# A change to a kernel

A Trainium2 kernel in Tile. Each change is traced through the code before it is run; then its result is given, and at the end why.

## The inputs

The reference program's inputs, by name, type and shape:

~~~text
x: float32 [16, 256, 512]
ctx_1024: float32 [16, 256, 512]
g_xattn: float32 [1]
g_ffn: float32 [1]
L0_xattn_Wq: float32 [512, 512]
L0_xattn_Wkv: float32 [512, 1024]
L0_ffn_gate_w: float32 [512, 8]
L0_ffn_gate_b: float32 [8]
L0_ffn_w1: float32 [8, 512, 512]
L0_ffn_b1: float32 [8, 512]
L0_ffn_w2: float32 [8, 512, 512]
L0_ffn_b2: float32 [8, 512]
L0_ffn_w3: float32 [8, 512, 512]
L0_ffn_b3: float32 [8, 512]
~~~

## The kernel

This version passes the check below. Parts that the changes do not touch are left out, as marked.

~~~python
from contextlib import ExitStack
import concourse.bass as bass
import concourse.tile as tile
from concourse import mybir
from concourse.masks import make_identity
from concourse._compat import with_exitstack
F32 = mybir.dt.float32
I32 = mybir.dt.int32
SP = mybir.EngineType.SP
PE = mybir.EngineType.PE
ACT = mybir.EngineType.Activation
DVE = mybir.EngineType.DVE
POOL = mybir.EngineType.Pool
AF = mybir.ActivationFunctionType
ALU = mybir.AluOpType
AX = mybir.AxisListType
PSUM = bass.MemoryType.PSUM
DRAM = bass.MemoryType.DRAM
P = 128
LN_EPS = 1e-5
@with_exitstack
def flamingo_gated_layer(
    ctx: ExitStack,
    tc: tile.TileContext,
    x: bass.AP,
    x_t: bass.AP,
    context_t: bass.AP,
    g_xattn: bass.AP,
    g_ffn: bass.AP,
    wq_t: bass.AP,
    wk_t: bass.AP,
    wv: bass.AP,
    gate_w: bass.AP,
    gate_b: bass.AP,
    w1: bass.AP,
    w2: bass.AP,
    w3: bass.AP,
    b_all: bass.AP,
    out: bass.AP,
):
    nc = tc.nc
    B, S, D = x.shape
    E = gate_w.shape[1]
    NT = B * S
    NC = D // P
    G = 512
    NG = NT // G
    TG = G // P
# ... lines 49 to 55 stand in the diff
    K = 2
# ... lines 57 to 65 stand in the diff
    x_f = x.flatten_outer_dims()
    x_ct = x_t.rearrange("(c p) n -> p c n", p=P)
    c_ct = context_t.rearrange("(c p) n -> p c n", p=P)
    o_f = out.flatten_outer_dims()
    const = ctx.enter_context(tc.tile_pool(name="const", bufs=1))
    resid = ctx.enter_context(tc.tile_pool(name="resid", bufs=1))
    stat = ctx.enter_context(tc.tile_pool(name="stat", bufs=3))
    dram = ctx.enter_context(tc.tile_pool(name="dram", bufs=1, space=DRAM))
    xg = [resid.tile([P, TG, D], F32, tag=f"x{g}", name=f"x{g}") for g in range(NG)]
    def load_value(src, low, high, why, behind=None):
        loads, values = nc.values_load_multi_w_load_instructions(
            src, engines=[SP], min_val=low, max_val=high,
            skip_runtime_bounds_check_because=why, bass_reorder=False,
        )
        if behind is not None:
            for ins in loads:
                tc.add_manual_dep(
                    ins.ins, behind.ins.name,
                    mybir.DependencyInfo(
                        mybir.DependencyClass.NoSync, mybir.DependencyReason.DATA
                    ),
                    reason="registers are few",
                )
        return values[0]
    def load_on_all(src, low, high, why):
        _, values = nc.values_load_multi_w_load_instructions(
            src, engines=[PE, DVE, ACT, POOL, SP], min_val=low, max_val=high,
            skip_runtime_bounds_check_because=why, bass_reorder=False,
        )
        return values[0]
    def load_x(g):
        nc.sync.dma_start(
            xg[g], x_f[g * G : (g + 1) * G, :].rearrange("(t p) d -> p t d", p=P)
        )
    ident = const.tile([P, P], F32, name="ident")
    make_identity(nc, ident)
    neg_half = const.tile([P, TG], F32, name="neg_half")
    nc.gpsimd.memset(neg_half, -0.5)
    rank = const.tile([P, 1, E], F32, name="rank")
    for e in range(E):
        nc.gpsimd.memset(rank[:, :, e : e + 1], float(E - e))
    ones = const.tile([P, P], F32, name="ones")
    nc.gpsimd.memset(ones, 1.0)
    before = const.tile([P, P], F32, name="before")
# ... lines 110 to 114 left out
    first = const.tile([P, E], F32, name="first")
    nc.gpsimd.iota(
        first, [[CAP, E]], base=0, channel_multiplier=0, allow_small_or_imprecise_dtypes=True
    )
    nc.vector.tensor_copy(head, first)
    g_raw = const.tile([P, 2], F32, name="g_raw")
    nc.scalar.dma_start(g_raw[:, 0:1], g_xattn.partition_broadcast(P))
    nc.scalar.dma_start(g_raw[:, 1:2], g_ffn.partition_broadcast(P))
    gate = const.tile([P, 2], F32, name="gate")
    nc.scalar.activation(gate, g_raw, AF.Tanh)
    EP = P // TG
    gw = const.tile([P, NC, EP], F32, name="gw")
    nc.gpsimd.memset(gw, 0.0)
    nc.scalar.dma_start(gw[:, :, :E], gate_w.rearrange("(c p) e -> p c e", p=P))
    gb = const.tile([BG * EP, 1], F32, name="gb")
    nc.gpsimd.memset(gb, 0.0)
    for b in range(BG):
        nc.scalar.dma_start(gb[b * EP : b * EP + E, :], gate_b.unsqueeze(1))
    picked = const.tile([P, NTT, EP], F32, name="picked")
    nc.gpsimd.memset(picked, 0.0)
    pickedT = const.tile([P, NG, P], F32, name="pickedT")
    vpart = const.tile([P, NC, NB], F32, name="vpart")
    pairs = const.tile([P, NTT, K, 2], I32, name="pairs")
    nc.gpsimd.iota(
        pairs[:, :, :, 0], [[P, NTT], [0, K]], base=0, channel_multiplier=1,
    )
# ... lines 141 to 146 stand in the diff
            st = stat.tile([P, 6], F32, tag="bn", name="bn")
            nc.vector.bn_stats(st, xg[g][:, t, :])
            nc.vector.bn_aggr(mv[:, t, :], st)
        return mv
    def deviations(mv, tag, times=1.0):
        veps = stat.tile([P, TG], F32, tag="veps", name="veps")
        nc.vector.tensor_scalar(veps, mv[:, :, 1], LN_EPS, times, ALU.add, ALU.mult)
        rstd = stat.tile([P, TG], F32, tag=f"rstd{tag}", name="rstd")
        nc.gpsimd.tensor_tensor(rstd, veps, neg_half, ALU.pow)
        return rstd
    gat = ctx.enter_context(tc.tile_pool(name="gat", bufs=1))
    tabs = ctx.enter_context(tc.tile_pool(name="tabs", bufs=1))
    none = gat.tile([P, ROWS // P, 2], I32, tag="xq", name="none")
    nc.gpsimd.memset(none[:, :, 0], NT)
    nc.gpsimd.memset(none[:, :, 1], 0)
    zeros = gat.tile([1, D], F32, tag="xnT", name="zeros")
    nc.gpsimd.memset(zeros, 0.0)
    def clear_lists():
        nc.sync.dma_start(lists.rearrange("(p r) k -> p r k", p=P), none)
        nc.sync.dma_start(tokens[NT:, :], zeros)
    rows1 = ctx.enter_context(tc.tile_pool(name="rows1", bufs=2))
# ... lines 168 to 174 stand in the diff
            )
            n0 = s.g * G + t * P
            nc.sync.dma_start(tokens[n0 : n0 + P, :], xn)
        s.xq = gat.tile([P, G // SQ, P], F32, tag="xq", name="xq")
        mine = tokens[s.g * G : (s.g + 1) * G, :]
        for q in range(4):
            nc.sync.dma_start(
                s.xq[q * SQ : (q + 1) * SQ],
# ... lines 183 to 189 stand in the diff
            out.rearrange("p c (t b) -> p t c b", b=SQ),
            quarters.rearrange("p t (c a) -> p t c a", a=SQ),
        )
    def logits(s):
        lp = ps_t.tile([P, S], F32, tag="pt", name="pt")
        for c in range(NC):
            for b in range(BG):
                nc.tensor.matmul(
                    lp[b * EP : (b + 1) * EP, :], gw[:, c, :],
                    s.xnT[:, c, b * S : (b + 1) * S],
# ... lines 200 to 207 stand in the diff
        nc.scalar.activation(pr, pr, AF.Exp, bias=nmax, accum_out=tot)
# ... lines 209 to 223 stand in the diff
        )
        shape = [P, TG, E]
        rank_bc = rank.broadcast_to(shape)
        left, s.hots = probs, []
        mine = pairs[:, s.g * TG : (s.g + 1) * TG, :, :].bitcast(F32)
        for i in range(K):
            top = mine[:, :, i, 1:2]
            nc.vector.tensor_reduce(top, left, AX.X, ALU.max)
            key = stat.tile(shape, F32, tag="key", name="key")
            nc.vector.tensor_tensor(key, left, top.broadcast_to(shape), ALU.is_equal)
            nc.vector.tensor_tensor(key, key, rank_bc, ALU.mult)
            best = stat.tile([P, TG, 1], F32, tag="best", name="best")
            nc.vector.tensor_reduce(best, key, AX.X, ALU.max)
            hot = stat.tile(shape, F32, tag=f"hot{i}", name=f"hot{i}")
            nc.vector.tensor_tensor(hot, rank_bc, best.broadcast_to(shape), ALU.is_equal)
            s.hots.append(hot)
            if i + 1 < K:
                left = stat.tile(shape, F32, tag="left", name="left")
# ... lines 242 to 254 stand in the diff
            nc.vector.tensor_tensor(head, cps[:, 1, t, :], head, ALU.add)
        for i in range(K):
            nc.vector.tensor_tensor(s.hots[i], s.hots[i], slot, ALU.mult)
            row = stat.tile([P, TG, 1], F32, tag=f"row{i}", name=f"row{i}")
            nc.vector.tensor_reduce(row, s.hots[i], AX.X, ALU.add)
            idx = stat.tile([P, TG], I32, tag=f"idx{i}", name=f"idx{i}")
            nc.vector.tensor_copy(idx, row.rearrange("p t o -> p (t o)"))
            for t in range(TG):
                at = bass.IndirectOffsetOnAxis(ap=idx[:, t : t + 1], axis=0)
                ins = nc.gpsimd.indirect_dma_start(
# ... lines 265 to 271 stand in the diff
    steps = tabs.tile([P, 1, NS], F32, name="steps")
    nc.gpsimd.iota(
        steps, [[0, 1], [SB, NS]], base=0, channel_multiplier=0,
        allow_small_or_imprecise_dtypes=True,
    )
    number = tabs.tile([P, NB, 1], F32, name="number")
    nc.gpsimd.iota(
        number, [[1, NB], [0, 1]], base=0, channel_multiplier=0,
        allow_small_or_imprecise_dtypes=True,
    )
    own = tabs.tile([P, NB, E], F32, name="own")
    table = tabs.tile([1, 2, NB], I32, name="table")
    def tabulate(begin, b0, n, whole):
        size = tabs.tile([P, E, 1], F32, tag="size", name="size")
        nc.vector.tensor_tensor(size, head.unsqueeze(2), begin.unsqueeze(2), ALU.subtract)
        if whole:
            nc.vector.tensor_scalar(size, size, float(1 - SB), None, ALU.add)
        shape = [P, E, NS]
        more = tabs.tile(shape, F32, tag="more", name="more")
        nc.vector.tensor_tensor(
            more, size.broadcast_to(shape), steps.broadcast_to(shape), ALU.is_gt
        )
        blocks = tabs.tile([P, E, 1], F32, tag="blocks", name="blocks")
        nc.vector.tensor_reduce(blocks, more, AX.X, ALU.add)
        until = tabs.tile([P, E + 1], F32, tag="until", name="until")
        nc.vector.memset(until, 0.0)
        for e in range(E):
            nc.vector.tensor_tensor(
                until[:, e + 1 : e + 2], until[:, e : e + 1], blocks[:, e, :], ALU.add
            )
        past = tabs.tile([P, NB, E + 1], F32, tag="past", name="past")[:, :n, :]
        shape = [P, n, E + 1]
        nc.vector.tensor_tensor(
            past, number[:, :n, :].broadcast_to(shape),
            until.unsqueeze(1).broadcast_to(shape), ALU.is_ge,
        )
        mine = own[:, b0 : b0 + n, :]
        nc.vector.tensor_tensor(mine, past[:, :, :E], past[:, :, 1:], ALU.subtract)
        shape = [P, n, E]
        base = tabs.tile([P, 1, E], F32, tag="base", name="base")
        nc.vector.scalar_tensor_tensor(
            base[:, 0, :], until[:, :E], -float(SB), begin, ALU.mult, ALU.add
        )
        nc.vector.tensor_scalar(base, base, -float(ZROW), None, ALU.add)
        at = tabs.tile([P, NB, E], F32, tag="at", name="at")[:, :n, :]
        nc.vector.scalar_tensor_tensor(
            at, number[:, :n, :].broadcast_to(shape), float(SB), base.broadcast_to(shape),
            ALU.mult, ALU.add,
        )
        nc.vector.tensor_tensor(at, at, mine, ALU.mult)
        place = tabs.tile([P, 2, NB, 1], F32, tag="place", name="place")[:, :, :n, :]
        nc.vector.tensor_reduce(place[:, 0], at, AX.X, ALU.add)
        nc.vector.tensor_scalar(place[:, 0], place[:, 0], float(ZROW), None, ALU.add)
        nc.vector.scalar_tensor_tensor(
            at, rank.broadcast_to(shape), -1.0, mine, ALU.mult, ALU.mult
        )
        nc.vector.tensor_reduce(place[:, 1], at, AX.X, ALU.add)
        nc.vector.tensor_scalar(
            place[:, 1], place[:, 1], float(E), float(E - 1), ALU.add, ALU.min
        )
        nc.vector.tensor_copy(
# ... lines 333 to 353 stand in the diff
        return load_value(
            table[:, 0, b : b + 1], 0, ZROW, "an entry of a list, or ZROW", behind
        )
# ... lines 357 to 420 stand in the diff
            return src.rearrange("(c p) o -> p c o", p=P)
        def projections():
            for c in range(NC):
                nc.sync.dma_start(wq_sb[:, c, :], weight(wq_t)[:, c, :])
                nc.sync.dma_start(wk_sb[:, c, :], weight(wk_t)[:, c, :])
        def inputs(g):
            xT = xTs[g % 2]
            nc.sync.dma_start(xT, x_ct[:, :, g * G : (g + 1) * G])
            ctxT = ctxTs[g % 2]
            nc.sync.dma_start(ctxT, c_ct[:, :, g * G : (g + 1) * G])
            load_x(g)
            return xT, ctxT
        def merge():
            pss = [ps_m.tile([P, D], F32, tag="mm", name="mm") for _ in range(NC)]
            for c in range(NC):
                mean = stat.tile([P, 1], F32, tag="wmean", name="wmean")
                nc.vector.tensor_reduce(mean, wq_sb[:, c, :], AX.X, ALU.add)
                nc.vector.tensor_scalar(mean, mean, 1.0 / D, None, ALU.mult)
                nc.vector.tensor_scalar(
                    wq_sb[:, c, :], wq_sb[:, c, :], mean, None, ALU.subtract
                )
                for dc in range(NC):
                    nc.tensor.matmul(
                        pss[dc], wq_sb[:, c, dc * P : (dc + 1) * P], wk_sb[:, c, :],
                        start=(c == 0), stop=(c == NC - 1),
                    )
            for dc in range(NC):
                nc.scalar.copy(m_sb[:, dc, :], pss[dc])
        exps_out = [
            [dram.tile([S, S], F32, name=f"exps{i}{b}") for b in range(BG)] for i in range(2)
        ]
        class Group:
            pass
        def begin(g):
            s = Group()
            s.g = g
            s.xT, s.ctxT = inputs(g)
            return s
        def scales(s):
            s.scale = deviations(norms(s.g, "a"), "a", float(D))
        def query(s, oc):
            ps = ps_m.tile([P, G], F32, tag="mm", name="mm")
            for c in range(NC):
                nc.tensor.matmul(
                    ps, m_sb[:, c, oc * P : (oc + 1) * P], s.xT[:, c, :],
                    start=(c == 0), stop=(c == NC - 1),
                )
            nc.scalar.copy(qT[:, oc, :], ps)
        def scores(s, b):
            if b == 0:
                s.exps, s.coefs = [], []
            sc = ps_s.tile([P, ST, S], F32, tag="sc", name="sc")
            for t in range(ST):
                q0 = b * S + t * P
                for c in range(NC):
                    nc.tensor.matmul(
                        sc[:, t, :], qT[:, c, q0 : q0 + P],
# ... lines 478 to 483 left out
            own = s.scale[:, b * ST : (b + 1) * ST]
# ... lines 485 to 487 left out
            for t in range(ST):
                nc.scalar.activation(
                    ex[:, t, :].rearrange("p (q k a) -> p k q a", q=4, a=SQ),
                    sc[:, t, :].rearrange("p (k q a) -> p k q a", q=4, a=SQ), AF.Exp,
                    bias=nbias[:, t : t + 1], scale=own[:, t : t + 1],
                    accum_out=tot[:, t : t + 1],
# ... lines 494 to 496 left out
        def weigh(s):
            for b in range(BG):
# ... lines 499 to 501 left out
                nc.vector.tensor_scalar(coef, inv, gate[:, 0:1], None, ALU.mult)
                s.coefs[b] = coef
        def values(s, t):
            if t == 0:
                s.v = acts.tile([P, TG, D], F32, tag="v", name="v")
            ps = ps_m.tile([P, D], F32, tag="mm", name="mm")
            for c in range(NC):
                nc.tensor.matmul(
                    ps, s.ctxT[:, c, t * P : (t + 1) * P], wv_sb[:, c, :],
                    start=(c == 0), stop=(c == NC - 1),
                )
            nc.scalar.copy(s.v[:, t, :], ps)
        def send_exps(s, b):
# ... lines 515 to 518 left out
            eq = work.tile([P, S // SQ, S // 4], F32, tag="eq", name="eq")
            for q in range(4):
                nc.sync.dma_start(
                    eq[q * SQ : (q + 1) * SQ],
                    away[:, q * S // 4 : (q + 1) * S // 4].rearrange("(t p) k -> p t k", p=SQ),
                )
            s.eqs.append(eq)
        def turn_exps(s, b):
            eT = work.tile([P, ST, S], F32, tag="eT", name="eT")
            turn_quarters(eT, s.eqs[b])
            s.eT.append(eT)
        def mix(s):
            s.mv = stat.tile([P, TG, 2], F32, tag="mvb", name="mv")
            for t in range(TG):
                b, own = divmod(t, ST)
                ps = ps_m.tile([P, D], F32, tag="mm", name="mm")
                for k in range(ST):
                    nc.tensor.matmul(
                        ps, s.eT[b][:, k, own * P : (own + 1) * P], s.v[:, b * ST + k, :],
                        start=(k == 0), stop=(k == ST - 1),
                    )
                row = xg[s.g][:, t, :]
                nc.vector.scalar_tensor_tensor(
                    row, ps, s.coefs[b][:, own : own + 1], row, ALU.mult, ALU.add
                )
                st = stat.tile([P, 6], F32, tag="bn", name="bn")
                nc.vector.bn_stats(st, row)
                nc.vector.bn_aggr(s.mv[:, t, :], st)
            s.rstd = deviations(s.mv, "b")
        with tc.manual_schedule(engines={PE, ACT, DVE, SP}):
            projections()
            now = begin(0)
            nc.sync.dma_start(wv_sb, weight(wv))
            clear_lists()
            merge()
            scales(now)
            for oc in range(NC):
                query(now, oc)
            last, who, rows = None, {}, {}
# ... lines 558 to 567 stand in the diff
                send_exps(now, 1)
# ... lines 569 to 586 stand in the diff
                        lists_a.rearrange("(p r) k -> p r k", p=P),
                        lists.rearrange("(p r) k -> p r k", p=P),
                    )
# ... lines 590 to 596 stand in the diff
                normalise(now)
                scales(after)
                turn_rows(now)
                for oc in range(NC):
# ... lines 601 to 702 stand in the diff
            n = 1
            for d in shape:
                n *= d
            names = "abcd"[: len(shape)]
            used[i] += n
            return rooms[i][:, used[i] - n : used[i]].rearrange(
                f"p ({' '.join(names)}) -> p {' '.join(names)}", **dict(zip(names, shape))
            )
        def summed(parts, owners):
            n = parts.shape[2]
            shape = [P, NC, E, n]
            by = top(0, *shape[1:])
            nc.vector.tensor_tensor(
                by, parts.unsqueeze(2).broadcast_to(shape),
                owners.rearrange("p b e -> p e b").unsqueeze(1).broadcast_to(shape), ALU.mult,
            )
            total = top(1, NC, E)
            nc.vector.tensor_reduce(total, by, AX.X, ALU.add)
            return total
        most = summed(vpart[:, :, : NF - 1], own[:, : NF - 1, :])
        rest = summed(vpart[:, :, NF - 1 :], own[:, NF - 1 :, :])
        vT = top(1, NC, TG, EP)
        nc.gpsimd.memset(vT, 0.0)
        shape = [P, NC, TG, E]
        nc.vector.tensor_tensor(
# ... lines 728 to 734 stand in the diff
            )
        v_sb = top(1, D)
# ... lines 737 to 743 stand in the diff
                strip = slice(t * EP, (t + 1) * EP)
                nc.tensor.matmul(
                    ps, pickedT[strip, g, :], v_sb[strip, :], start=True, stop=True
# ... lines 747 to 755 stand in the diff
            queue.dma_start(
                o_f[g * G : (g + 1) * G, :].rearrange("(t p) d -> p t d", p=P), xg[g]
            )
_INS = [
    "x", "x_t", "ctx_t", "g_xattn", "g_ffn", "wq_t", "wk_t", "wv",
    "L0_ffn_gate_w", "L0_ffn_gate_b", "L0_ffn_w1", "L0_ffn_w2", "L0_ffn_w3", "b_all",
]
_OUT = (16, 256, 512)
def kernel(**inputs):
# ... lines 765 to 768 left out
    b_all = _np.stack([_np.asarray(inputs[f"L0_ffn_b{i}"]) for i in (1, 2, 3)], axis=1)
    b_all = b_all.reshape(b_all.shape[0], 3, -1, P).transpose(0, 3, 1, 2)
    inputs["b_all"] = b_all.reshape(b_all.shape[0], P, -1)
# ... lines 772 to 783 left out
    for name in _INS:
        a = _np.ascontiguousarray(inputs[name])
        arrays[f"in_{name}"] = a
        args.append(
            nc.dram_tensor(f"in_{name}", a.shape, mybir.dt.from_np(a.dtype), kind="ExternalInput").ap()
        )
    args.append(nc.dram_tensor("out_0", _OUT, F32, kind="ExternalOutput").ap())
# ... lines 791 to 794 left out
~~~

## The check

Each version is built for the chip and then run in the instruction-level simulator with its race detector on. The run must end, and the outputs must be finite and agree with the reference within bounds. A version can fail by a data race, a semaphore race, a deadlock, NaN or inf, wrong values, a read of memory that it has not written, or a refusal by the build. The simulator fills memory that was never written with NaN and refuses most reads of bytes that still belong to an earlier tile. Tile gives a tile its slot at its first write; tiles of one tag take their slots in the order in which the code first writes them, while other ready work may be reordered; a deadlock over slots is found when the kernel is built.

## Change 1, to the kernel above

~~~diff
--- before.py
+++ after.py
@@ -49,7 +49,8 @@
     BG = G // S
     ST = S // P
     NTT = NT // P
-    SB = 264
+    H = 264
+    SB = 2 * H
     SQ = P // 4
     SBT = -(-SB // SQ)
     SL = SBT * SQ
@@ -57,9 +58,10 @@
     NF = -(-NT * K // SB)
     NB = (NT * K + E * (SB - 1)) // SB
     NS = -(-NT // SB)
-    NA = 6
-    GA = NG - 2
+    NA, GA = 3, NG - 2
+    NM, GM = 5, NG - 1
     assert GA * G * K >= NA * SB + E * (SB - 1)
+    assert GM * G * K >= NM * SB + E * (SB - 1)
     CAP = NT + SB
     ZROW = E * CAP
     ROWS = -(-(ZROW + SL) // P) * P
@@ -141,6 +143,7 @@
     tokens = dram.tile([NT + 1, D], F32, name="tokens")
     lists = dram.tile([ROWS, 2], I32, name="lists")
     lists_a = dram.tile([ROWS, 2], I32, name="lists_a")
+    lists_m = dram.tile([ROWS, 2], I32, name="lists_m")
     def norms(g, tag):
         mv = stat.tile([P, TG, 2], F32, tag=f"mv{tag}", name="mv")
         for t in range(TG):
@@ -168,7 +171,7 @@
     ps_t = ctx.enter_context(tc.tile_pool(name="ps_t", bufs=2, space=PSUM))
     def normalise(s):
         for t in range(TG):
-            xn = gat.tile([P, D], F32, tag="xn", name="xn", bufs=5)
+            xn = gat.tile([P, D], F32, tag="xn", name="xn", bufs=4)
             nc.vector.tensor_scalar(
                 xn, xg[s.g][:, t, :], s.mv[:, t, 0:1], s.rstd[:, t : t + 1],
                 ALU.subtract, ALU.mult,
@@ -183,7 +186,7 @@
                 mine[:, q * P : (q + 1) * P].rearrange("(t p) d -> p t d", p=SQ),
             )
     def turn_rows(s):
-        s.xnT = gat.tile([P, NC, G], F32, tag="xnT", name="xnT")
+        s.xnT = gat.tile([P, NC, SL], F32, tag="xnT", name="xnT")[:, :, :G]
         turn_quarters(s.xnT, s.xq)
     def turn_quarters(out, quarters):
         nc.vector.transpose(
@@ -200,8 +203,10 @@
                     start=(c == 0), stop=(c == NC - 1),
                 )
         n = BG * EP
-        pr = gat.tile([n, S], F32, tag="pr", name="pr")
-        nc.scalar.activation(pr, lp[:n, :], AF.Identity, bias=gb)
+        s.pr = gat.tile([n, S], F32, tag="pr", name="pr")
+        nc.scalar.activation(s.pr, lp[:n, :], AF.Identity, bias=gb)
+    def soften(s):
+        n, pr = BG * EP, s.pr
         nmax = stat.tile([n, 1], F32, tag="gmax", name="gmax")
         nc.vector.tensor_reduce(nmax, pr, AX.X, ALU.max, negate=True)
         tot = stat.tile([n, 1], F32, tag="gtot", name="gtot")
@@ -209,15 +214,16 @@
         inv = stat.tile([n, 1], F32, tag="ginv", name="ginv")
         nc.vector.reciprocal(inv, tot)
         nc.vector.tensor_scalar(pr, pr, inv, None, ALU.mult)
-        s.pr = pr
-    def choose(s):
-        pt = ps_t.tile([P, ST, BG, EP], F32, tag="pt", name="pt")
+    def show_probs(s):
+        pt = s.pt = ps_t.tile([P, ST, BG, EP], F32, tag="pt", name="pt")
         n = BG * EP
         for t in range(ST):
             nc.tensor.transpose(
                 pt[:, t].rearrange("p b e -> p (b e)"), s.pr[:, t * P : (t + 1) * P],
                 ident[:n, :n],
             )
+    def choose(s):
+        pt = s.pt
         probs = stat.tile([P, TG, E], F32, tag="probs", name="probs")
         nc.vector.tensor_copy(
             probs.rearrange("p (b t) e -> p t b e", b=BG), pt[:, :, :, :E]
@@ -242,13 +248,16 @@
                 nc.vector.scalar_tensor_tensor(left, hot, -2.0, probs, ALU.mult, ALU.add)
         both = picked[:, s.g * TG : (s.g + 1) * TG, :E]
         nc.vector.tensor_tensor(both, s.hots[0], s.hots[1], ALU.add)
-    def place(s):
+    def count(s):
         both = picked[:, s.g * TG : (s.g + 1) * TG, :]
-        cps = ps_t.tile([P, 2, TG, E], F32, tag="pt", name="pt")
+        cps = s.cps = ps_t.tile([P, 2, TG, E], F32, tag="pt", name="pt")
         nc.tensor.matmul(cps[:, 0], before, both[:, :, :E], start=True, stop=True)
         nc.tensor.matmul(cps[:, 1], ones, both[:, :, :E], start=True, stop=True)
         tps = ps_t.tile([P, P], F32, tag="pt", name="pt")
         nc.tensor.transpose(tps, both.rearrange("p t e -> p (t e)"), ident)
+        nc.scalar.copy(pickedT[:, s.g, :], tps)
+    def place(s):
+        cps = s.cps
         slot = stat.tile([P, TG, E], F32, tag="slot", name="slot")
         for t in range(TG):
             nc.vector.tensor_tensor(slot[:, t, :], cps[:, 0, t, :], head, ALU.add)
@@ -265,7 +274,6 @@
                     out=lists, out_offset=at, in_=pairs[:, s.g * TG + t, i, :], in_offset=None
                 )
                 apart("lists", ins)
-        nc.scalar.copy(pickedT[:, s.g, :], tps)
     def apart(group, ins):
         tc.declare_no_dep(ins.ins, group=group, reason="the rows are different")
         tc.add_to_no_dep_group(group, ins.ins)
@@ -333,21 +341,29 @@
             table[:, :, b0 : b0 + n], place[:1].rearrange("p k b o -> p k (b o)")
         )
         return until
+    def untaken(n):
+        taken = tabs.tile([P, E, 1], F32, tag="taken", name="taken")
+        nc.vector.tensor_reduce(
+            taken, own[:, :n, :].rearrange("p b e -> p e b"), AX.X, ALU.add
+        )
+        begin = tabs.tile([P, E], F32, tag="begin", name="begin")
+        nc.vector.scalar_tensor_tensor(
+            begin, taken.rearrange("p e o -> p (e o)"), float(SB), first, ALU.mult, ALU.add
+        )
+        return begin
     def tabulate_early():
         tabulate(first, 0, NA, True)
+    def tabulate_more():
+        tabulate(untaken(NA), NA, NM - NA, True)
     def tabulate_rest():
-        taken = tabs.tile([P, E, 1], F32, name="taken")
-        nc.vector.tensor_reduce(
-            taken, own[:, :NA, :].rearrange("p b e -> p e b"), AX.X, ALU.add
-        )
-        begin = tabs.tile([P, E], F32, name="begin")
-        nc.vector.scalar_tensor_tensor(
-            begin, taken.rearrange("p e o -> p (e o)"), float(SB), first, ALU.mult, ALU.add
-        )
-        until = tabulate(begin, NA, NB - NA, False)
+        until = tabulate(untaken(NM), NM, NB - NM, False)
         extra = tabs.tile([1, 1], I32, name="extra")
-        nc.vector.tensor_scalar(extra, until[:1, E:], -float(NF - NA), None, ALU.add)
+        nc.vector.tensor_scalar(extra, until[:1, E:], -float(NF - NM), None, ALU.add)
         return extra
+    def lists_of(b):
+        return lists_a if b < NA else lists_m if b < NM else lists
+    def groups_of(b):
+        return GA if b < NA else GM if b < NM else NG
     issued = []
     def load_start(b):
         behind = issued[-1] if issued else None
@@ -357,64 +373,77 @@
     def load_tokens(b):
         r = load_start(b)
         who = tabs.tile([SQ, SBT, 2], I32, tag="who", name="who", bufs=4)
-        src = lists_a if b < NA else lists
+        src = lists_of(b)
         ins = nc.sync.dma_start(
             who, src[bass.ds(r, SL), :].rearrange("(t p) k -> p t k", p=SQ)
         )
         issued.append(ins)
         return who
+    class Rows:
+        pass
     def gather(b, who):
-        def keep(ins):
-            if b < NA:
-                tc.keep_in_program_order(ins)
-        at = tabs.tile([P, SBT], I32, tag="quarter", name="quarter", bufs=2)
+        r = Rows()
+        r.b, r.next = b, 0
+        r.at = tabs.tile([P, SBT], I32, tag="quarter", name="quarter", bufs=2)
         for q in range(4):
-            keep(nc.gpsimd.tensor_scalar(
-                at[q * SQ : (q + 1) * SQ, :], who[:, :, 0], 4.0, float(q), ALU.mult, ALU.add
+            tc.keep_in_program_order(nc.gpsimd.tensor_scalar(
+                r.at[q * SQ : (q + 1) * SQ, :], who[:, :, 0], 4.0, float(q), ALU.mult, ALU.add
             ))
-        if b < NA:
-            keep(nc.gpsimd.tensor_scalar(at, at, 4.0 * GA * G - 1, None, ALU.min))
-        rows = rows1.tile([P, SBT, P], F32, tag="xr", name="xr")
-        src = (tokens[: GA * G, :] if b < NA else tokens).rearrange("n (q d) -> (n q) d", q=4)
-        for t in range(SBT):
-            keep(nc.gpsimd.indirect_dma_start(
-                out=rows[:, t, :], out_offset=None, in_=src,
-                in_offset=bass.IndirectOffsetOnAxis(ap=at[:, t : t + 1], axis=0),
+        if b < NM:
+            tc.keep_in_program_order(nc.gpsimd.tensor_scalar(
+                r.at, r.at, 4.0 * groups_of(b) * G - 1, None, ALU.min
             ))
-        return rows
-    def turn(rows):
-        xT = rows1.tile([P, NC, SL], F32, tag="xT", name="xT")
-        turn_quarters(xT, rows)
-        return xT
-    def load_expert(b):
+        r.rows = rows1.tile([P, SBT, P], F32, tag="xr", name="xr")
+        return r
+    def fetch(r, until=SBT):
+        src = (tokens[: groups_of(r.b) * G, :] if r.b < NM else tokens).rearrange(
+            "n (q d) -> (n q) d", q=4
+        )
+        for t in range(r.next, until):
+            tc.keep_in_program_order(nc.gpsimd.indirect_dma_start(
+                out=r.rows[:, t, :], out_offset=None, in_=src,
+                in_offset=bass.IndirectOffsetOnAxis(ap=r.at[:, t : t + 1], axis=0),
+            ))
+        r.next = until
+    def turn(xT, r, i):
+        n = NC // 2
+        turn_quarters(
+            xT[:, i * n : (i + 1) * n, :], r.rows[:, :, i * n * SQ : (i + 1) * n * SQ]
+        )
+    class Expert:
+        pass
+    def open_expert(b):
+        x = Expert()
         behind = issued[-1] if issued else None
-        e = load_value(
+        x.e = load_value(
             table[:, 1, b : b + 1], 0, E - 1, "clamped to the last expert", behind
         )
-        ws = []
-        bias = tabs.tile([P, 3 * NC], F32, tag="bias", name="bias", bufs=3)
-        nc.sync.dma_start(bias, b_all[bass.ds(e, 1)].rearrange("o p c -> p (o c)"))
-        for w in (w1, w2, w3):
-            t = wide_tile("w_e")
-            ins = nc.sync.dma_start(
-                t, w[bass.ds(e, 1)].rearrange("o (c p) f -> p (o c) f", p=P)
-            )
-            ws.append(t)
+        x.bias = tabs.tile([P, 3 * NC], F32, tag="bias", name="bias", bufs=3)
+        nc.sync.dma_start(x.bias, b_all[bass.ds(x.e, 1)].rearrange("o p c -> p (o c)"))
+        x.ws, x.sums = [], []
+        return x
+    def load_layer(x):
+        t = raw.tile([P, NC, D], F32, tag="w", name="w_e")
+        w = (w1, w2, w3)[len(x.ws)]
+        ins = nc.sync.dma_start(
+            t, w[bass.ds(x.e, 1)].rearrange("o (c p) f -> p (o c) f", p=P)
+        )
+        x.ws.append(t)
         issued.append(ins)
-        return ws, bias
-    held, weights = {}, {}
-    wide = ctx.enter_context(tc.tile_pool(name="wide", bufs=6))
-    def wide_tile(name):
-        return wide.tile([P, NC, D], F32, tag="wide", name=name)
+    raw = ctx.enter_context(tc.tile_pool(name="raw", bufs=3))
+    weights = {}
+    held = {}
     with (
+        tc.tile_pool(name="wide", bufs=1) as wide,
         tc.tile_pool(name="acts", bufs=1) as acts,
         tc.tile_pool(name="work", bufs=2) as work,
         tc.tile_pool(name="ps_m", bufs=4, space=PSUM) as ps_m,
         tc.tile_pool(name="ps_s", bufs=2, space=PSUM) as ps_s,
     ):
-        xTs, ctxTs = [wide_tile("xT0"), None], [wide_tile("ctxT0"), None]
-        m_sb, xTs[1] = wide_tile("m_sb"), wide_tile("xT1")
-        qT, ctxTs[1] = wide_tile("qT"), wide_tile("ctxT1")
+        wide_sb = [wide.tile([P, NC, D], F32, name=f"wide{i}") for i in range(3)]
+        early = [raw.tile([P, NC, D], F32, tag="w", name=f"early{i}") for i in range(3)]
+        xTs, ctxTs = [early[0], early[1]], [wide_sb[0], wide_sb[1]]
+        qT, m_sb = wide_sb[2], early[2]
         wq_sb, wk_sb = xTs[1], qT
         wv_sb = acts.tile([P, NC, D], F32, name="wv_sb")
         def weight(src):
@@ -558,10 +587,10 @@
             for g in range(NG):
                 after = None
                 if g + 1 == NG:
-                    for b in range(3):
+                    for b in range(NA):
                         who[b] = load_tokens(b)
-                    for b in range(2):
-                        rows[b] = gather(b, who[b])
+                    rows[0] = gather(0, who[0])
+                    fetch(rows[0])
                 scores(now, 0)
                 send_exps(now, 0)
                 scores(now, 1)
@@ -569,18 +598,24 @@
                 if g + 1 < NG:
                     after = begin(g + 1)
                 else:
-                    weights[0] = load_expert(0)
+                    weights[0] = open_expert(0)
+                    load_layer(weights[0])
                 if last:
                     logits(last)
+                    soften(last)
                 weigh(now)
                 values(now, 0)
                 values(now, 1)
                 if last:
+                    show_probs(last)
                     choose(last)
+                if not after:
+                    load_layer(weights[0])
                 turn_exps(now, 0)
                 values(now, 2)
                 turn_exps(now, 1)
                 if last:
+                    count(last)
                     place(last)
                 if g == GA:
                     nc.sync.dma_start(
@@ -590,7 +625,17 @@
                     tabulate_early()
                 values(now, 3)
                 if not after:
-                    held[0] = turn(rows[0])
+                    nc.sync.dma_start(
+                        lists_m.rearrange("(p r) k -> p r k", p=P),
+                        lists.rearrange("(p r) k -> p r k", p=P),
+                    )
+                    tabulate_more()
+                    load_layer(weights[0])
+                    rows[1] = gather(1, who[1])
+                    fetch(rows[1], 4)
+                    held[0] = gat.tile([P, NC, SL], F32, tag="xnT", name="xnT")
+                    for i in range(2):
+                        turn(held[0], rows[0], i)
                 mix(now)
                 if not after:
                     break
@@ -601,102 +646,201 @@
                     query(after, oc)
                 last, now = now, after
     with (
-        tc.tile_pool(name="hid", bufs=1) as hid,
-        tc.tile_pool(name="rows2", bufs=2) as rows2,
-        tc.tile_pool(name="ps_f", bufs=4, space=PSUM) as ps_f,
-        tc.tile_pool(name="ps_x", bufs=2, space=PSUM) as ps_x,
+        tc.tile_pool(name="hid", bufs=3) as hid,
+        tc.tile_pool(name="comb", bufs=1) as comb,
+        tc.tile_pool(name="rows2", bufs=1) as rows2,
+        tc.tile_pool(name="ps_f", bufs=2, space=PSUM) as ps_f,
     ):
+        def hidden(name):
+            return hid.tile([P, NC, SL], F32, tag="h", name=name)
+        def pair(tag):
+            return [ps_f.tile([P, H], F32, tag=tag, name=f"ps_{tag}") for _ in range(2)]
         def load_weights(b):
             r = load_start(b)
             wbc = rows2.tile([P, SB, 2], I32, tag="wbc", name="wbc")
-            src = lists_a if b < NA else lists
             ins = nc.sync.dma_start(
                 wbc.rearrange("p r k -> p (r k)"),
-                src[bass.ds(r, SB), :].rearrange("r k -> (r k)").partition_broadcast(P),
+                lists_of(b)[bass.ds(r, SB), :].rearrange("r k -> (r k)").partition_broadcast(P),
             )
             issued.append(ins)
             return wbc[:, :, 1].bitcast(F32)
-        def layer(w_sb, src, put):
-            for oc in range(NC):
-                ps = ps_f.tile([P, SB], F32, tag="ff", name="ff")
-                for c in range(NC):
-                    nc.tensor.matmul(
-                        ps, w_sb[:, c, oc * P : (oc + 1) * P], src[:, c, :SB],
-                        start=(c == 0), stop=(c == NC - 1),
-                    )
-                put(oc, ps)
-        def experts(b, xT, ws, bias, wbc):
-            h1 = hid.tile([P, NC, SB], F32, tag="h1", name="h1")
-            h2 = hid.tile([P, NC, SB], F32, tag="h2", name="h2")
-            def act(i, oc, dst, ps):
+        def add(out, a, b):
+            nc.vector.tensor_tensor(out, a, b, ALU.add)
+        def sub(out, a, b):
+            nc.vector.tensor_tensor(out, a, b, ALU.subtract)
+        def part(w, i, j):
+            n, d = NC // 2, D // 2
+            return w[:, n * j : n * (j + 1), d * i : d * (i + 1)]
+        def sums(x):
+            w = x.ws[len(x.sums)]
+            s = comb.tile([P, 3, NC // 2, D // 2], F32, tag="s", name="s", bufs=2)
+            s2, s3, s4 = s[:, 0], s[:, 1], s[:, 2]
+            sub(s3, part(w, 0, 0), part(w, 1, 0))
+            add(part(w, 1, 0), part(w, 1, 0), part(w, 1, 1))
+            sub(s2, part(w, 1, 0), part(w, 0, 0))
+            sub(s4, part(w, 0, 1), s2)
+            x.sums.append((part(w, 1, 0), s2, s3, s4))
+        def layer(x, i, src, early=(), late=()):
+            w = x.ws[i]
+            s1, s2, s3, s4 = x.sums[i]
+            def half(a, j):
+                return src[:, 2 * a : 2 * a + 2, j * H : (j + 1) * H]
+            t1, t2, t3, t4 = (
+                comb.tile([P, 2, H], F32, tag=f"t{n}", name=f"t{n}") for n in range(4)
+            )
+            u2, u3 = (comb.tile([P, 2, H], F32, tag=f"u{n}", name=f"u{n}") for n in range(2))
+            sub(t1, half(0, 1), half(0, 0))
+            sub(t2, half(1, 1), t1)
+            sub(t3, half(1, 1), half(0, 1))
+            sub(t4, half(1, 0), t2)
+            for work in early:
+                work()
+            dst = hidden("h")
+            def product(ps, a, b, first):
+                for o in range(2):
+                    for k in range(2):
+                        nc.tensor.matmul(
+                            ps[o], a[:, k, o * P : (o + 1) * P], b[:, k, :],
+                            start=(first and k == 0), stop=(k == 1),
+                        )
+            def out(a, j, o):
+                return dst[:, 2 * a + o, j * H : (j + 1) * H]
+            def put(a, j, o, ps):
+                c = i * NC + 2 * a + o
                 nc.scalar.activation(
-                    dst, ps, AF.Relu, bias=bias[:, i * NC + oc : i * NC + oc + 1]
-                )
-            def put3(oc, ps):
-                y = rows2.tile([P, SB], F32, tag="y", name="y", bufs=3)
-                act(2, oc, y, ps)
-                wy = rows2.tile([P, SB], F32, tag="wy", name="wy", bufs=2)
-                nc.vector.scalar_tensor_tensor(
-                    wy, y, 1.0, wbc, ALU.mult, ALU.mult, accum_out=vpart[:, oc, b : b + 1],
-                )
-            layer(ws[0], xT, lambda oc, ps: act(0, oc, h1[:, oc, :], ps))
+                    out(a, j, o), ps, AF.Relu, bias=x.bias[:, c : c + 1]
+                )
+            ps_x, ps_w, ps_z = pair("x"), pair("w"), pair("z")
+            product(ps_x, part(w, 0, 0), half(0, 0), True)
+            for o in range(2):
+                nc.scalar.copy(ps_w[o], ps_x[o])
+            product(ps_z, s1, t1, True)
+            product(ps_x, s2, t2, False)
+            for o in range(2):
+                nc.scalar.copy(u2[:, o, :], ps_x[o])
+            product(ps_w, part(w, 0, 1), half(1, 0), False)
+            for o in range(2):
+                put(0, 0, o, ps_w[o])
+            ps_y = pair("w")
+            for o in range(2):
+                add(ps_y[o], ps_z[o], u2[:, o, :])
+            product(ps_x, s3, t3, False)
+            for o in range(2):
+                nc.scalar.copy(u3[:, o, :], ps_x[o])
+                add(out(1, 1, o), ps_z[o], u3[:, o, :])
+                put(1, 1, o, out(1, 1, o))
+            product(ps_y, s4, half(1, 1), False)
+            for o in range(2):
+                put(0, 1, o, ps_y[o])
+            for work in late:
+                work()
+            product(ps_x, part(w, 1, 1), t4, False)
+            for o in range(2):
+                put(1, 0, o, ps_x[o])
+            return dst
+        pending = []
+        def flush(n):
+            for work in pending[:n]:
+                work()
+            del pending[:n]
+        def value(b, oc, y, wbc):
+            row = y[:, oc, :SB]
+            nc.vector.scalar_tensor_tensor(
+                row, row, 1.0, wbc, ALU.mult, ALU.mult, accum_out=vpart[:, oc, b : b + 1]
+            )
+        def one(b, after, extra={}):
+            x = weights[b]
+            if len(x.ws) < 3:
+                load_layer(x)
+            if b + 2 < after and b + 2 in who:
+                rows[b + 2] = gather(b + 2, who[b + 2])
+                fetch(rows[b + 2])
+            h = layer(
+                x, 0, held[b],
+                [lambda: flush(2), lambda: sums(x)] + extra.get("early0", []),
+                [lambda: flush(2)] + extra.get("late0", []),
+            )
             yield
-            layer(ws[1], h1, lambda oc, ps: act(1, oc, h2[:, oc, :], ps))
-            yield
-            layer(ws[2], h2, put3)
-        def one(b, after):
             wbc = load_weights(b)
-            if b + 2 < after:
-                rows[b + 2] = gather(b + 2, who[b + 2])
             if b + 1 < after:
-                weights[b + 1] = load_expert(b + 1)
-            if b + 3 < after:
-                who[b + 3] = load_tokens(b + 3)
-            layers = experts(b, held[b], *weights[b], wbc)
-            next(layers)
-            yield
-            next(layers)
+                weights[b + 1] = open_expert(b + 1)
+                load_layer(weights[b + 1])
+            h = layer(
+                x, 1, h, [lambda: sums(x)] + extra.get("early1", []), extra.get("late1", [])
+            )
             yield
             if b + 1 < after:
-                held[b + 1] = turn(rows[b + 1])
-            for _ in layers:
-                pass
+                load_layer(weights[b + 1])
+            if b + 3 < after and b + 3 not in who and b + 3 not in (NM, NM + 1):
+                who[b + 3] = load_tokens(b + 3)
+            if b + 1 < after:
+                held[b + 1] = hidden("xT")
+                h = layer(
+                    x, 2, h,
+                    [
+                        lambda: turn(held[b + 1], rows[b + 1], 0),
+                        lambda: sums(weights[b + 1]),
+                    ],
+                    [lambda: turn(held[b + 1], rows[b + 1], 1)],
+                )
+            else:
+                h = layer(x, 2, h)
+            for oc in range(NC):
+                pending.append(lambda oc=oc: value(b, oc, h, wbc))
         def run(steps):
             for _ in steps:
                 pass
-        with tc.manual_schedule(engines={PE, ACT, DVE, SP}):
+        ORDER = {PE, ACT, DVE, SP}
+        with tc.manual_schedule(engines=ORDER):
+            fetch(rows[1])
+            for ps in pair("w"):
+                nc.tensor.matmul(ps, ident, held[0][:, 0, :H], start=True, stop=True)
+            sums(weights[0])
             nc.vector.memset(vpart[:, :, NF:], 0.0)
-            block = one(0, NF + 1)
+            run(one(0, NF + 1, {
+                "late0": [lambda: normalise(now)], "late1": [lambda: turn_rows(now)],
+            }))
+            logits(now)
+            block = one(1, NF + 1, {
+                "early0": [lambda: soften(now)], "early1": [lambda: choose(now)],
+            })
             next(block)
-            normalise(now)
+            show_probs(now)
+            run(block)
+            block = one(2, NF + 1, {"early1": [lambda: place(now)]})
             next(block)
+            count(now)
             run(block)
-            turn_rows(now)
-            block = one(1, NF + 1)
+            extra = []
+            block = one(3, NF + 1, {"early1": [lambda: extra.append(tabulate_rest())]})
             next(block)
-            logits(now)
             next(block)
-            choose(now)
+            for b in range(NM, NM + 2):
+                who[b] = load_tokens(b)
+            rows[NM] = gather(NM, who[NM])
+            fetch(rows[NM])
             run(block)
-            place(now)
-            extra = tabulate_rest()
-        with tc.manual_schedule(engines={PE}):
-            for b in range(2, NA):
+            for b in range(4, NM):
                 run(one(b, NF + 1))
-        count = load_on_all(extra, 0, NB - NF, "blocks beyond those of any routing")
-        with tc.manual_schedule(engines={PE}):
-            for b in range(NA, NF):
+        extras = load_on_all(extra[0], 0, NB - NF, "blocks beyond those of any routing")
+        with tc.manual_schedule(engines=ORDER):
+            for b in range(NM, NF):
                 run(one(b, NF + 1))
-        for n in tc.Switch(count, NB - NF + 1):
+            flush(NC)
+        begun = weights[NF].ws, weights[NF].sums
+        for n in tc.Switch(extras, NB - NF + 1):
             issued.clear()
-            with tc.manual_schedule(engines={PE}):
+            weights[NF].ws, weights[NF].sums = list(begun[0]), list(begun[1])
+            with tc.manual_schedule(engines=ORDER):
                 if n > 1:
                     who[NF + 1] = load_tokens(NF + 1)
                     rows[NF + 1] = gather(NF + 1, who[NF + 1])
+                    fetch(rows[NF + 1])
                 if n > 2:
                     who[NF + 2] = load_tokens(NF + 2)
                 for b in range(NF, NF + n):
                     run(one(b, NF + n))
+                flush(NC)
         rooms = [gat.tile([P, NC * D], F32, tag=tag, name="room") for tag in ("xq", "xnT")]
         used = [0, 0]
         def top(i, *shape):
@@ -728,7 +872,7 @@
             vT[:, :, :, :E], most.unsqueeze(2).broadcast_to(shape),
             rest.unsqueeze(2).broadcast_to(shape), ALU.add,
         )
-        vps = ps_x.tile([P, D], F32, tag="px", name="px")
+        vps = ps_t.tile([P, D], F32, tag="pt", name="vps")
         for c in range(NC):
             nc.tensor.transpose(
                 vps[:, c * P : (c + 1) * P], vT[:, c].rearrange("p t e -> p (t e)"), ident
@@ -737,7 +881,7 @@
         nc.vector.tensor_scalar(v_sb, vps, gate[:, 1:2], None, ALU.mult)
         for g in range(NG):
             for t in range(TG):
-                pool, tag = ((ps_f, "ff"), (ps_x, "px"), (ps_f, "ff"), (ps_t, "pt"))[t]
+                pool, tag = ((ps_f, "x"), (ps_f, "z"), (ps_f, "w"), (ps_t, "pt"))[t]
                 ps = pool.tile(
                     [P, D], F32, tag=tag, name="out_ps"
                 )
@@ -747,9 +891,9 @@
                 )
                 row = xg[g][:, t, :]
                 if t == TG - 1:
-                    add = rows2.tile([P, D], F32, tag="add", name="add", bufs=2)
-                    nc.scalar.copy(add, ps)
-                    nc.gpsimd.tensor_tensor(row, row, add, ALU.add)
+                    more = hid.tile([P, D], F32, tag="h", name="more")
+                    nc.scalar.copy(more, ps)
+                    nc.gpsimd.tensor_tensor(row, row, more, ALU.add)
                 else:
                     nc.vector.tensor_tensor(row, ps, row, ALU.add)
             queue = nc.scalar if g % 2 else nc.sync
~~~

### Trace

**Step 1. The hunks in order.**
- Sizes: H=264, SB=528, NA=3, NM=5, GM=7.
- New DRAM list `lists_m`.
- `xn` goes to bufs 4; `xnT` becomes SL wide.
- `logits` splits off `soften`; `choose` splits off `show_probs`; `place` splits off `count`.
- `untaken`, `tabulate_more`, `lists_of` and `groups_of` are added.
- `gather` splits off `fetch`; `turn` works on half the chunks.
- `load_expert` becomes `open_expert` plus `load_layer`.
- New pool `raw` (bufs 3); `wide` shrinks to three tiles of the first phase.
- The last group's iteration copies `lists_m` and turns block 0.
- Second phase: pools `hid` (3), `comb`, `rows2`, and `ps_f` with tags x, w, z. `layer` uses seven products instead of eight. `pending`, new overlaps, and all four engines ordered.
- Switch cases restore `ws` and `sums`.
- Tail: other PSUM tags, and `more` in tag h.

**Step 2. Constants.** NT=4096, SBT=17, SL=544, NF=16, NS=8. With E=8 (E comes from an input, taken as 8), NB=12408//528=23. The asserts give 6144 ≥ 1584+4216=5800 and 7168 ≥ 2640+4216=6856. ZROW=8·4624=36992 and ROWS=37632, so the last read ends at 37536, inside. The remainder after five blocks is 5552 rows. That makes 11 to 18 blocks, so `extra` lies in 0..7, the bounds of `load_on_all`.

**Step 3. PSUM banks.** Phase 2 has `ps_t` 2 plus three tags of 2, which is 8. A [P,264] F32 tile is 1056 bytes, one bank. Output tiles of 512 columns are exactly one bank.

**Step 4. SBUF, second phase, in bytes.**
- resid 65536; const about 11400; raw 24576.
- gat 8192+8704+8192+1024=26112; rows1 2·8704=17408.
- tabs about 4750; stat about 4500 (a few of its tags are left out).
- hid 26112; comb 12288+8448+4224=24960; rows2 4224.

The sum is about 209600 against about 212,800. It fits, with some 3 KiB spare. Phase 1 keeps 48 KiB of wide tiles as before, and rows1 and `xn` shrink.

**Step 5. Is the seven-product algebra right?** A(i,j)=`part(w,i,j)` and B(a,j)=`half(a,j)`. `s3`=A00−A10; s1=A10+A11, in place; s2=s1−A00; s4=A01−s2. t1=B01−B00, t2=B11−t1, t3=B11−B01, t4=B10−t2.
- ps_x holds A00B00, then adds s2t2, s3t3 and A11t4. The sign of t4 is flipped, so the sum is C10, put at (1,0).
- ps_w is the first product plus A01B10, C00.
- ps_y is z+u2+s4B11, C01.
- z+u3 is C11.

All four land in their own halves.

**Step 6. Do the accumulations onto ScalarE and VectorE data add?** `nc.scalar.copy(ps_w[o], ps_x[o])` precedes matmuls without start. The Trainium skill's PSUM page says such writes do not change the written bits, and a matmul then adds only where the bit is set. The bits come from `nc.tensor.matmul(ps, ident, held[0][:, 0, :H], start=True, stop=True)` on both slots of w, columns 0..263. No later start=True hits tag w before the output loop, and x and z have other banks. The ps_y adds land in the same banks. Bits stay set. `add(ps_y[o], ps_z[o], u2...)` has one PSUM input and a 4-byte output, which is legal.

**Step 7. Are `ws` and `sums` present when `layer` reads them?** `x.sums[i]` is read before the early work. Layer 0 finds sums[0] (made before block 0, or in the previous block's layer 2). Its early work makes sums[1], and layer 1's makes sums[2]. From block 1 on, `ws` holds two entries at entry, and `load_layer` adds the third. The raw slot of layer i is refilled only after layer i's products. The s tag has two buffers; the third sums wait for layer 0's matmuls, already ahead on PE.

**Step 8. Queue cycles inside a layer.** ACT: w copies, u2, put(0,0), u3, put(1,1), put(0,1), put(1,0). DVE: t, early, ps_y adds, C11 adds, late. PE: x, z, x, w, x, y, x. ps_y waits for put(0,0), which waits for the w product, which waits only for copies. No cycle. Tag h: at layer 2 the live tiles are layer 1's output, xT and the new output, three in all. In the next layer 0 they are xT, the pending output and the new one. `flush` empties the pending tile before layer 1's `wbc` load. That closes `wbc` with one buffer.

**Step 9. raw in phase 1.** early0, early1 and early2 are last read by query(7) or before, at the end of iteration 6. The three weight loads of iteration 7 find them free. `wq_sb`=early1 is read by `merge` before begin(1) refills it.

**Step 10. gat xnT, one buffer.** `held[0]` is written after logits(6) and read in block 0 layer 0. `turn_rows(now)` comes in late1 of layer 1, when those matmuls are ahead. xq is loaded in late0. No tile waits on a later one.

**Step 11. Gathers.** Block 0 is fetched at iteration 7. Block 1 gets four columns there and the other 13 at phase 2's start. Block 2's rows need rows[0], already turned. Blocks 3 and 4 read `lists_m`, copied after place(6), with tokens cut at 7 groups and indices clamped. who[5] and who[6] are excluded inside `one` and loaded after `tabulate_rest`; one(4) gathers rows[6]. All 17 columns of each rows tile are written before `turn`.

**Step 12. ps_t.** lp, pt, cps and tps alternate over two slots. tps waits for `choose`, earlier on DVE, and the next lp waits for `place`. For the last group, `show_probs` follows `soften`, and `count` follows `choose`.

**Step 13. The Switch.** `begun` copies lists, so each case starts with two layers and one sum. The test `b + 3 not in who` is different. `who` is not reset between cases. If cases are traced upwards, n=4 loads who[NF+3]; n=5 finds it present, does not load it, and gathers through a tile written only in case 4. Cases 5 to 7 therefore name a list tile that their own path never wrote. At run time this matters only with 5 or more extra blocks, that is, 21 or more. The mean count is 1024 and two blocks hold 1056, so moderately uneven routing gives extras of about 1 to 4. Whether the build accepts the crossing is not shown. With slots from a free pool, the stale tiles NF+3..NF+5 hold three of four slots in case 7, and the fourth can rotate.

**Step 14. Tail.** `summed` needs 480 and 256 elements of 2048. `more` is SBUF, so the Pool add is legal. The local functions `count` and `add` clash with no variable now.

**Step 15. Weighing.** The `who` reuse across cases is a real defect, but it bites only with 21 or more blocks or if the build rejects or deadlocks on it. Everything on the common path closes. The riskiest new access there is the accumulation onto engine-written PSUM, whose written bits the `ident` matmul sets on both w slots. The forecast is a pass, with the Switch as the main doubt.

Verdict before the run: it passes the check (chance of passing: 60 in 100).

### Result

The version deadlocked.

~~~text
DeadlockException: Deadlock detected!
Tile s_7428 (needed by I-7429, InstTensorTensor from kernel.py::670) is waiting for a slot of tag 's' (without tag= or offset=, a tile's tag is its name) of pool 'comb' (bufs=2); all of that tag's slots are held by s_7269, s_7353.
If the tiles on a line above must be live at the same time, raise bufs= for their tag or give some of them another tag.
  line 935, in kernel: with _tile.TileContext(nc) as tc:
~~~

## Why change 1 failed

Another version passed the same check. Against the failing version (the hunks that bear on the fault; 3 others are left out):

~~~diff
--- before.py
+++ after.py
@@ -821,23 +822,29 @@
             fetch(rows[NM])
             run(block)
             for b in range(4, NM):
-                run(one(b, NF + 1))
+                run(one(b, NF))
         extras = load_on_all(extra[0], 0, NB - NF, "blocks beyond those of any routing")
         with tc.manual_schedule(engines=ORDER):
             for b in range(NM, NF):
-                run(one(b, NF + 1))
+                run(one(b, NF))
             flush(NC)
-        begun = weights[NF].ws, weights[NF].sums
         for n in tc.Switch(extras, NB - NF + 1):
             issued.clear()
-            weights[NF].ws, weights[NF].sums = list(begun[0]), list(begun[1])
             with tc.manual_schedule(engines=ORDER):
-                if n > 1:
-                    who[NF + 1] = load_tokens(NF + 1)
-                    rows[NF + 1] = gather(NF + 1, who[NF + 1])
-                    fetch(rows[NF + 1])
-                if n > 2:
-                    who[NF + 2] = load_tokens(NF + 2)
+                ahead = range(NF, min(NF + 3, NF + n))
+                for b in ahead:
+                    who[b] = load_tokens(b)
+                for b in ahead[:2]:
+                    rows[b] = gather(b, who[b])
+                    fetch(rows[b])
+                for b in ahead[:1]:
+                    weights[b] = open_expert(b)
+                    load_layer(weights[b])
+                    load_layer(weights[b])
+                    sums(weights[b])
+                    held[b] = hidden("xT")
+                    for i in range(2):
+                        turn(held[b], rows[b], i)
                 for b in range(NF, NF + n):
                     run(one(b, NF + n))
                 flush(NC)
~~~

The build stops on pool `comb`, tag `s`, which has `bufs=2`. Before `tc.Switch`, `one(15, NF + 1)` reaches `sums(weights[b + 1])` and makes the first sums of block NF. The cases then share them through `begun = weights[NF].ws, weights[NF].sums` and `list(begun[1])`.

The list is copied, but the tile in it is the same one. Tile's release of a tile depends on all its accessors, and every case with n ≥ 1 reads this one in layer 0. It therefore stays live until the last case has been ordered.

The likely place is the first such case, n=1; the message names no case. There s_7269 is the shared tile, s_7353 is the second sums made in layer 0, and s_7428 is the third. The third is requested by `[lambda: sums(x)]` in layer 1's early work, before layer 1's products read s_7353. Both slots are held. The shared tile waits for later cases, which are ordered after this one.

The rule comes from Tile's release rule; the message confirms that both slots are held. The repair's `run(one(b, NF))` starts nothing of block NF outside the Switch. Each case makes its own with `open_expert`, two `load_layer` calls, `sums` and `turn`. That cures the cycle.

On a chip. The build stops while the instructions are being ordered, so no program exists and nothing reaches a chip.

The trace in hindsight. Step 13 went wrong. It met `begun` and `weights[NF].sums = list(begun[1])` and concluded only that "each case starts with two layers and one sum". It assumed that copying the list gives each case a fresh start, and did not ask when the shared tile's slot comes free.

Counting tag `s` over case n=1 would have shown it: one tile from before the Switch that later cases still read, one for layer 1, and a third wanted while both live, against `bufs=2`. Step 7 closed the third sums with "wait for layer 0's matmuls, already ahead on PE". That holds for straight-line blocks, but not for block NF, whose first sums have readers in several cases. Step 15's "Everything on the common path closes" was false for the same reason: the build orders every case, and it stopped on this one whatever the routing.

The other fault in step 13, the stale `who` across cases, is real in the code. The hunks shown load `who` afresh in each case for the first three of its blocks; they do not print the test `b + 3 not in who` in `one`, so whether the passing version keeps it is not shown, and the effect of the fault was not run. The step's estimate of 1 to 4 extra blocks had no support in the printed code.

To carry over. When work is started before a `tc.Switch` and finished in its cases, count for each tag the tiles made outside that any case reads. Each keeps its slot through all the cases, so every case must fit in the slots that remain.
